# A change to a kernel

A Trainium2 kernel in raw Bass. Each change is traced through the code before it is run; then its result is given, and at the end why.

## The inputs

The reference program's inputs, by name, type and shape:

~~~text
x: float32 [4, 256, 128]
ctx_1024: float32 [4, 256, 128]
mask_Bx1xSxS2_fk1: float32 [4, 1, 256, 256]
mask_Bx1xSxS2_bf1: bool [4, 1, 256, 256]
L0_attn_w_q: float32 [128, 16, 64]
L0_attn_w_k: float32 [128, 16, 64]
L0_attn_w_v: float32 [128, 16, 64]
L0_attn_w_o: float32 [128, 16, 64]
L0_xattn_Wq: float32 [128, 128]
L0_xattn_Wk: float32 [128, 128]
L0_xattn_Wv: float32 [128, 128]
L0_ffn_rhs: float32 [128, 128]
L1_attn_in_proj_w: float32 [512, 128]
L1_attn_conv_w: float32 [256, 1, 4]
L1_attn_conv_b: float32 [256]
L1_attn_x_proj_w: float32 [40, 256]
L1_attn_dt_proj_w: float32 [256, 8]
L1_attn_dt_proj_b: float32 [256]
L1_attn_A_log: float32 [256, 16]
L1_attn_D: float32 [256]
L1_attn_out_proj_w: float32 [128, 256]
L1_attn_conv_b_w: float32 [256, 1, 4]
L1_attn_conv_b_b: float32 [256]
L1_attn_x_proj_b_w: float32 [40, 256]
L1_attn_dt_proj_b_w: float32 [256, 8]
L1_attn_dt_proj_b_b: float32 [256]
L1_attn_A_b_log: float32 [256, 16]
L1_attn_D_b: float32 [256]
L1_xattn_wq: float32 [128, 128]
L1_xattn_bq: float32 [128]
L1_xattn_wk: float32 [128, 128]
L1_xattn_bk: float32 [128]
L1_xattn_wv: float32 [128, 128]
L1_xattn_bv: float32 [128]
L1_xattn_wo: float32 [128, 128]
L1_xattn_bo: float32 [128]
L1_ffn_ln_gamma: float32 [128]
L1_ffn_ln_beta: float32 [128]
L1_ffn_fc1_q: int32 [128, 512]
L1_ffn_fc1_scales: float32 [1, 512]
L1_ffn_fc1_bias: float32 [512]
L1_ffn_fc2_q: int32 [512, 128]
L1_ffn_fc2_scales: float32 [4, 128]
L1_ffn_fc2_bias: float32 [128]
L2_attn_Wq: float32 [128, 128]
L2_attn_Wk: float32 [128, 128]
L2_attn_Wv: float32 [128, 128]
L2_attn_Wg: float32 [128, 128]
L2_attn_Wgk1: float32 [128, 16]
L2_attn_Wgk2: float32 [16, 128]
L2_attn_bgk2: float32 [128]
L2_attn_gamma: float32 [128]
L2_attn_beta: float32 [128]
L2_attn_Wout: float32 [128, 128]
L2_xattn_Wsym: float32 [1, 64]
L2_xattn_Wq: float32 [192, 128]
L2_xattn_bq: float32 [128]
L2_xattn_Wk: float32 [192, 128]
L2_xattn_bk: float32 [128]
L2_xattn_Wv: float32 [192, 128]
L2_xattn_bv: float32 [128]
L2_xattn_Wo: float32 [128, 128]
L2_xattn_bo: float32 [128]
L2_xattn_distance_scale: float32 [1]
L2_xattn_parity_strength: float32 [1]
L2_xattn_localization_length: float32 [1]
L2_ffn_router_w: float32 [8, 128]
L2_ffn_w_gate: float32 [8, 176, 128]
L2_ffn_w_up: float32 [8, 176, 128]
L2_ffn_w_down: float32 [8, 128, 176]
L3_attn_wq: float32 [128, 128]
L3_attn_bq: float32 [128]
L3_attn_wk: float32 [128, 128]
L3_attn_bk: float32 [128]
L3_attn_wv: float32 [128, 128]
L3_attn_bv: float32 [128]
L3_attn_wo: float32 [128, 128]
L3_attn_bo: float32 [128]
L3_attn_rot_cos: float32 [512, 4]
L3_attn_rot_sin: float32 [512, 4]
L3_xattn_Wq: float32 [128, 128]
L3_xattn_Wkv: float32 [16, 128]
L3_xattn_Wc: float32 [128, 128]
L3_ffn_wqkv: float32 [2, 128, 1536]
L3_ffn_q_scale: float32 [2, 64]
L3_ffn_k_scale: float32 [2, 64]
L3_ffn_wo: float32 [2, 512, 128]
L3_ffn_ln_g: float32 [2, 128]
L3_ffn_ln_b: float32 [2, 128]
L3_ffn_w1: float32 [2, 128, 682]
L3_ffn_b1: float32 [2, 682]
L3_ffn_w2: float32 [2, 341, 128]
L3_ffn_b2: float32 [2, 128]
~~~

## The kernel

This version passes the check below. Parts that the changes do not touch are left out, as marked.

~~~python
import math
from contextlib import ExitStack
import numpy as np
import concourse.bass as bass
from concourse import mybir
F32 = mybir.dt.float32
U32 = mybir.dt.uint32
U8 = mybir.dt.uint8
I32 = mybir.dt.int32
ACT = mybir.ActivationFunctionType
ALU = mybir.AluOpType
AX = mybir.AxisListType
P = 128
B = 4
S = 256
T = B * S
HALF = 512
# ... lines 18 to 22 left out
class Core:
# ... lines 24 to 38 left out
    def w(self, name):
        group, at, rows, n = self.fields[name]
        if group == "const":
            return self.const[0:rows, at:at + n]
        assert group == self.group, (group, self.group)
        return self.arena[self.stages.index(group) % 2][0:rows, at:at + n]
    def prefetch(self, sp, i):
        if i < len(self.stages):
            g = self.stages[i]
            sp.dma_start(self.arena[i % 2][:, 0:self.width(g)], self.dram["pack_" + g]).then_inc(self.loaded, 16)
# ... lines 49 to 65 left out
        self.eng, self.sem, self.n, self.reg, self.per = eng, sem, 0, None, 0
# ... lines 67 to 79 left out
def stream(K, tag, jobs, banks=8, dve_first=None, act_last=None, on_pool=None):
# ... lines 81 to 86 left out
    with ExitStack() as stack:
        sem = Sems(nc, stack, tag)
# ... lines 89 to 103 left out
        def _(act):
            for j, (eng, _, _, evacuate) in enumerate(jobs):
                if eng == "act":
                    act.wait_ge(product_done, j + 1)
                    evacuate(K.bank[j % banks]).then_inc(taken["act"], 1)
# ... lines 109 to 115 left out
        def _(dve):
# ... lines 117 to 119 left out
            for j, (eng, _, _, evacuate) in enumerate(jobs):
                if eng == "dve":
                    dve.wait_ge(product_done, j + 1)
                    evacuate(K.bank[j % banks]).then_inc(taken["dve"], 1)
def weights_wait(K, sp, tag):
    i = K.stages.index(tag)
    K.group = tag
    sp.wait_ge(K.loaded, 16 * (i + 1))
    if i == 0:
        sp.dma_start(K.ctx[:], K.dram["ctx"]).then_inc(K.late_in, 16)
    if i == 1:
        sp.wait_ge(K.late_in, 16)
    K.prefetch(sp, i + 1)
def weights_in(K, tag):
    with K.nc.Block() as block:
        @block.sync
        def _(sp):
            weights_wait(K, sp, tag)
def add_and_norm(K, tag, products=None, bias=None, y=None, add=None):
    nc, x = K.nc, K.x
    with ExitStack() as stack:
        sem = Sems(nc, stack, tag)
# ... lines 142 to 163 left out
        def _(act):
# ... lines 165 to 168 left out
            for h in range(2):
                act.wait_ge(var_done, h + 1)
                nc.scalar.activation(inv_std[:, h], K.bank[4 + h][:], ACT.Ln, bias=K.w("eps")).then_inc(logged, 1)
# ... lines 172 to 191 left out
def attention(K, tag, H, DH, q, k, v, outT, mask, masked_from, batches=B):
# ... lines 193 to 195 left out
    NU, NB, NT = len(units), 4, 2
    TURN, VALUES = 3, 4
    ident = K.w("ident")
# ... lines 199 to 201 left out
    with ExitStack() as stack:
        sem = Sems(nc, stack, tag)
        def sb(name, shape, dt=F32):
            return stack.enter_context(nc.sbuf_tensor(f"{tag}_{name}", shape, dt))
# ... lines 206 to 209 left out
        mask_ready, scores_done, max_done, exp_done = (sem(n) for n in ("mask_ready", "scores_done", "max_done",
# ... lines 211 to 215 left out
        scores_bank, turned_bank, out_bank = K.bank[0:4], K.bank[4:6], K.bank[6:8]
# ... lines 217 to 219 left out
        def _(pe):
            def scores(i):
                b, g = units[i]
                banks = scores_bank[2 * (i % 2):2 * (i % 2) + 2]
                if i >= 2:
                    pe.wait_ge(exp_done, 2 * (i - 1))
                for sc in range(2):
                    for side in range(2):
                        at = b * S + sc * P
                        nc.tensor.matmul(banks[side][:, columns[sc]], head(q[:, g, at:at + P], side),
                                         head(k[:, g, b * S:b * S + keys[sc].stop], side), start=(sc == 0), stop=False,
                                         skip_group_check=True)
                for side in range(2):
                    for sc in range(2):
                        lo = masked_from[sc]
                        last = nc.tensor.matmul(banks[side][:, columns[sc].start + lo:columns[sc].stop], K.ident_bf,
                                                mask_bf[:, sc, lo:keys[sc].stop], start=False, stop=(sc == 1),
                                                skip_group_check=True)
# ... lines 238 to 271 left out
        def _(act):
            def exponentials(i, side):
                act.wait_ge(max_done, 2 * i + side + 1)
                if i >= NB:
                    act.wait_ge(turned, 2 * (i - NB) + 2)
                for sc in range(2):
                    last = nc.scalar.activation(probs[:, i % NB, side, columns[sc]],
                                                scores_bank[2 * (i % 2) + side][:, columns[sc]], ACT.Exp,
                                                bias=negmax[:, i % NB, side, sc:sc + 1],
                                                accum_out=sums[:, i % NB, side, sc:sc + 1])
                last.then_inc(exp_done, 1)
            def take(i):
# ... lines 284 to 286 left out
                nc.scalar.activation(probsT[:, i % NT, 1], turned_bank[1][:, 0:WIDTH], ACT.Copy).then_inc(taken[1], 1)
# ... lines 288 to 294 left out
        def _(dve):
            nc.vector.tensor_copy(mask_bf[:], mask).then_inc(mask_ready, 1)
            def maximum(i, side):
# ... lines 298 to 302 left out
                last.then_inc(max_done, 1)
            def reciprocal(i):
                dve.wait_ge(exp_done, 2 * i + 2)
# ... lines 306 to 329 left out
        def _(pool):
            for i in range(NU):
                pool.wait_ge(recip_done, i + 1)
                for sc in range(2):
                    part = probs[:, i % NB, :, columns[sc]]
                    last = nc.gpsimd.tensor_tensor(part, part, rsum[:, i % NB, :, sc:sc + 1].to_broadcast(
# ... lines 336 to 338 left out
H8, DH8, NG8 = 16, 8, 4
ROWS8 = 48
SLOTS_Q = {0: (slice(0, 3),), 1: (slice(3, 5),), 2: (slice(5, 6),)}
SLOTS_K = {0: (slice(0, 4, 3), slice(5, 6)), 1: (slice(1, 5, 3),), 2: (slice(2, 3),)}
SHIFT = 3
def narrow_constants(K):
# ... lines 345 to 354 stand in the diff
    K.v_heads = sb("v_heads", [P, 2 * B, NG8, 4, 32])
    K.shiftsT, K.nothing = sb("shiftsT", [P, 2, 2, 2, 64], BF16), sb("nothing", [P, 8])
def clear_head_buffers(K, pool, cleared):
    nc = K.nc
    nc.gpsimd.memset(K.nothing[:], 0.0)
    nc.gpsimd.memset(K.shiftsT[:], 0.0)
    nc.gpsimd.memset(K.v_heads[:], 0.0).then_inc(cleared, 1)
    pool.wait_ge(cleared, 1)
    for j in range(NG8):
        at = DH8 * ((j + 2) % NG8)
        nc.gpsimd.memset(K.v_heads[:, :, j, :, at:at + DH8], 1.0)
def attention8(K, tag, q, k, v, out, mask=None, maskT=None, by_feature=False):
    nc = K.nc
    masked = mask is not None
    NP, NQ, LEAD = 2 * NG8 * B, NG8 * B, 6
    SPB = 2 * NG8
    GATHER_AT, SUMS_AT, WARM = SPB + 3, SPB + 5, 4
    with ExitStack() as stack:
        def sb(name, shape, dt=F32):
            return stack.enter_context(nc.sbuf_tensor(f"{tag}_{name}", shape, dt))
# ... lines 375 to 377 left out
        rows = sb("rows", [P, 2 * NG8, B, 2, S], BF16)
        top = sb("top", [P, 4, 2, 2, 2])
        shift_left = sb("shift_left", [P, 2, 8])
        shifts = sb("shifts", [P, 2, S], BF16)
        probs = [sb("probs0", [P, 4, HALF]), sb("probs1", [P, 4, HALF]), rest[:].rearrange("p n (i s) -> p (n i) s", i=2)]
        gathered, inv = sb("gathered", [P, HALF]), sb("inv", [P, S])
# ... lines 384 to 397 stand in the diff
        shifted_done, exp_done, pv_done = sem("shifted_done"), sem("exp_done"), sem("pv_done")
        out_gathered, sums_done, sums_logged, inverted, scaled, out_done = (
            sem(n) for n in ("out_gathered", "sums_done", "sums_logged", "inverted", "scaled", "out_done"))
        block = stack.enter_context(nc.Block())
        scores_bank, shifted_bank, shifts_bank, out_bank = K.bank[0:2], K.bank[2:6], K.bank[6], K.bank[7]
        KEYS, QUERIES = 0, 1
        pieces = [(b, n) for b in range(B) for n in (KEYS, QUERIES)]
        source = (k, q)
        def piece(i, part=None):
            b, n = pieces[i]
            at = tokens(b)
            return source[n][:, at] if part is None else parts[n][:, part, at]
        def left(i):
            b, n = pieces[i]
            return rest[:, n, tokens(b)]
        def side_rows(side):
# ... lines 414 to 421 stand in the diff
                if b >= 1:
                    sp.wait_ge(rows_in[b - 1], 16 * 2)
                count = 0
                for part, ready in ((0, rounded), (1, rounded2), (2, split)):
                    for n in (KEYS, QUERIES):
                        sp.wait_ge(ready, 2 * b + n + 1)
                        src = parts[n][:, part, tokens(b)]
                        for at in (SLOTS_K, SLOTS_Q)[n][part]:
                            dst = slots[at, :, :, b, n].rearrange("s d h t -> (d h) s t")
                            sp.dma_start(dst, src.unsqueeze(1).to_broadcast([P, dst.shape[1], S])).then_inc(stored[b], 16)
                            count += 1
                sp.wait_ge(stored[b], 16 * count)
                for side in range(2):
# ... lines 435 to 446 stand in the diff
            def row(n, side, p, c=None):
                quad, t = divmod(p, 2)
                b, j = divmod(quad, NG8)
                at = rows[side_rows(side), 4 * t + j, b, n, :]
                return at if c is None else at[:, c * P:(c + 1) * P]
            def scores(p):
                if p % SPB == 0:
                    pe.wait_ge(rows_in[p // SPB], 16 * 2)
                for side in range(2):
                    if 2 * p + side >= 2:
                        pe.wait_ge(max_done, 2 * p + side - 1)
                    for c in range(2):
                        last = nc.tensor.matmul(scores_bank[side][:, c * S:(c + 1) * S], row(QUERIES, side, p, c),
                                                row(KEYS, side, p), start=True, stop=True)
                    last.then_inc(scores_done, 1)
            def turn_shifts(n):
# ... lines 463 to 465 left out
                if 2 * n - 2 > SUMS_AT:
                    pe.wait_ge(sums_logged, (2 * n - 2 - SUMS_AT) // SPB + 1)
                for c in range(2):
                    last = nc.tensor.matmul(shifts_bank[:, c * P:(c + 1) * P],
                                            K.shiftsT[:, n % 2, c].rearrange("p s r -> p (s r)"),
                                            K.ident_bf, start=True, stop=True)
                last.then_inc(shifts_done, 1)
            def shifted(p):
                n, t = divmod(p, 2)
                b, j = divmod(n, NG8)
                if t == 0:
# ... lines 477 to 506 stand in the diff
                    pe.wait_ge(values_ready, 1)
                if c == 0:
                    pe.wait_ge(exp_done, 4 * (n + 1))
                    if j == 0 and b >= 1:
                        pe.wait_ge(out_gathered, b)
                region = slice((j // 2) * S, (j // 2 + 1) * S)
                for col in range(4):
                    side, t = divmod(col, 2)
                    last = nc.tensor.matmul(out_bank[32 * col:32 * col + 32, region], K.v_heads[:, 2 * b + c, j, col, :],
                                            probs[n % 3][:, 2 * t + side, c * S:(c + 1) * S],
                                            start=(j == 0 and c == 0), stop=(j % 2 == 1 and c == 1),
                                            skip_group_check=True)
                last.then_inc(pv_done, 1)
            def sums(b):
                pe.wait_ge(out_gathered, b + 1)
                pe.wait_ge(shifts_taken, min(NQ, (SPB * b + SUMS_AT - 1) // 2 + 2))
# ... lines 523 to 526 left out
            for p in range(-LEAD, NP + 3):
                if p + LEAD < NP:
                    scores(p + LEAD)
                if 0 <= p < NP:
# ... lines 531 to 533 left out
                if p % 2 == 1 and p >= 3 and (p - 3) // 2 % NG8 > 0:
                    values((p - 3) // 2, 0)
                if p % 2 == 0 and p >= 4:
                    n = (p - 4) // 2
                    for c in (0, 1) if n % NG8 == 0 else (1,):
                        values(n, c)
                if p >= SUMS_AT and (p - SUMS_AT) % SPB == 0:
                    sums((p - SUMS_AT) // SPB)
            sums(B - 1)
        @block.scalar
        def _(act):
            nc.scalar.preload_act_table_set(LN_EXP)
            for b in range(B):
                for i in (2 * b, 2 * b + 1):
                    nc.scalar.activation(piece(i, 0), piece(i), ACT.Copy).then_inc(rounded, 1)
# ... lines 549 to 566 stand in the diff
                    act.wait_ge(shifted_done, 4 * (n - 1))
                nc.scalar.activation(shifts[:, n % 2], shifts_bank[:, 0:S], ACT.Copy).then_inc(shifts_taken, 1)
            def exponential(u):
                n, at = divmod(u, 4)
                act.wait_ge(shifted_done, u + 1)
                if n >= 3 and at == 0:
                    act.wait_ge(pv_done, 2 * (n - 2))
                if masked and n == 1 and at == 0:
                    act.wait_ge(mask_split, B)
                if n == 2 and at == 0:
                    act.wait_ge(split, 2 * B)
                nc.scalar.activation(probs[n % 3][:, at], shifted_bank[at][:], ACT.Exp).then_inc(exp_done, 1)
            def gather(b):
                act.wait_ge(pv_done, 2 * NG8 * (b + 1))
                if b >= 1:
                    act.wait_ge(out_done, b)
                nc.scalar.activation(gathered[:], out_bank[:], ACT.Copy).then_inc(out_gathered, 1)
# ... lines 584 to 590 left out
            take_shifts(0)
            for p in range(NP):
                if p % 2 == 1 and p // 2 + 1 < NQ:
                    take_shifts(p // 2 + 1)
                if p > SPB and p % SPB == GATHER_AT % SPB:
                    gather((p - GATHER_AT) // SPB)
                if p > SUMS_AT and (p - 1 - SUMS_AT) % SPB == 0:
# ... lines 598 to 606 stand in the diff
        def _(pool):
            for j in range(NG8):
                last = nc.gpsimd.tensor_copy(K.v_heads[:, :, j, :, DH8 * j:DH8 * j + DH8],
                                             v[:].rearrange("p c (g j d) -> p c g j d", j=NG8, d=DH8)[:, :, :, j])
            last.then_inc(values_ready, 1)
            if masked:
                for b in range(B):
                    pool.wait_ge(mask_rounded, b + 1)
                    nc.gpsimd.tensor_tensor(mask_rest[:, b], flat_mask(b), mask_parts[:, 0, b], ALU.subtract
                                            ).then_inc(mask_less, 1)
                for b in range(B):
                    pool.wait_ge(mask_rounded2, b + 1)
                    nc.gpsimd.tensor_tensor(mask_parts[:, 2, b], mask_rest[:, b], mask_parts[:, 1, b], ALU.subtract
                                            ).then_inc(mask_split, 1)
            own = 0
            for n in range(NQ):
                peak = top[:, n % 4]
                part = [K.shiftsT[:, n % 2].rearrange("p c s r -> p c s r")[:, :, :, i:i + SHIFT + 1:SHIFT].rearrange(
# ... lines 625 to 627 left out
                pool.wait_ge(max_done, 4 * (n + 1))
                if n >= 2:
                    pool.wait_ge(shifts_done, n - 1)
                nc.gpsimd.tensor_tensor(part[0], peak, zero, ALU.add).then_inc(pool_own, 1)
                pool.wait_ge(pool_own, own + 1)
                nc.gpsimd.tensor_tensor(rest8, peak, part[0], ALU.subtract).then_inc(pool_own, 1)
                pool.wait_ge(pool_own, own + 2)
                nc.gpsimd.tensor_tensor(part[1], rest8, zero, ALU.add).then_inc(pool_own, 1)
                pool.wait_ge(pool_own, own + 3)
                nc.gpsimd.tensor_tensor(part[2], rest8, part[1], ALU.subtract).then_inc(shifts_split, 1)
                own += 3
        @block.vector
        def _(dve):
# ... lines 641 to 645 left out
                    dve.wait_ge(rounded2, i + 1)
                    nc.vector.tensor_tensor(piece(i, 2), left(i), piece(i, 1), ALU.subtract).then_inc(split, 1)
            def maximum(u):
                n, at = divmod(u, 4)
                b = n // NG8
                t, side = divmod(at, 2)
                dve.wait_ge(scores_done, u + 1)
# ... lines 653 to 662 stand in the diff
                    last = nc.vector.tensor_reduce(top[:, n % 4, t, :, side],
                                                   scores_bank[side][:].rearrange("p (c m) -> p c m", c=2), AX.X, ALU.max)
                last.then_inc(max_done, 1)
            def normalise(b):
                first, last = gathered[:, 0:S], gathered[:, S:2 * S]
                dve.wait_ge(inverted, b + 1)
                nc.vector.scalar_tensor_tensor(out=first, in0=first, scalar=K.w("first_rows"), in1=inv[:],
# ... lines 670 to 678 left out
            for p in range(-LEAD, NP):
                if p + LEAD < NP:
                    for side in range(2):
                        maximum(2 * (p + LEAD) + side)
                if p > SUMS_AT and (p - 2 - SUMS_AT) % SPB == 0:
                    normalise((p - 2 - SUMS_AT) // SPB)
# ... lines 685 to 687 left out
def copy_job(K, eng, rows, n, pairs, dst):
    def evacuate(bank):
        src = bank[0:rows, 0:n]
        if eng == "act":
            return K.nc.scalar.activation(dst, src, ACT.Copy)
# ... lines 693 to 697 left out
def L0_attn(K):
# ... lines 699 to 702 left out
    with ExitStack() as stack:
        outT = stack.enter_context(nc.sbuf_tensor("L0_attn_outT", [P, NG, T], F32))
        with ExitStack() as inner:
# ... lines 706 to 719 left out
            attention(K, "L0_attn_core", H, DH, q, k, v, outT,
                      mask=K.w("L0_attn.causal").rearrange("p (c m) -> p c m", c=2), masked_from=(0, P))
        add_and_norm(K, "L0_attn_norm", lambda h: [(K.w("L0_attn.wo")[:, g * P:(g + 1) * P],
                                                    outT[:, g, h * HALF:(h + 1) * HALF]) for g in range(NG)])
def L0_xattn(K):
# ... lines 725 to 728 left out
    with ExitStack() as stack:
        def sb(name, shape):
            return stack.enter_context(nc.sbuf_tensor(f"L0_xattn_{name}", shape, F32))
# ... lines 732 to 734 left out
        with ExitStack() as inner:
# ... lines 736 to 756 left out
            def _(act):
                for c4 in range(2):
                    act.wait_ge(product_done, 4 + c4 + 1)
                    nc.scalar.activation(v[:, 4 * c4:4 * c4 + 4, :], K.bank[2 * c4][:].rearrange(
                        "p (c d) -> p c d", c=4), ACT.Copy).then_inc(v_taken, 1)
            @block.vector
            def _(dve):
                chain = Chain(dve, own)
                for i, (_, _, _, cos, sin, dst) in enumerate(sides):
                    for h in range(2):
# ... lines 767 to 770 left out
                        part = [turned[:, h, j].rearrange("p (b s) -> p b s", b=2) for j in range(2)]
# ... lines 772 to 790 left out
def L0_ffn(K):
    nc, x = K.nc, K.x
    weights_in(K, "L0_ffn")
    ident = K.w("ident")
    with ExitStack() as stack:
        def sb(name, shape):
            return stack.enter_context(nc.sbuf_tensor(f"L0_ffn_{name}", shape, F32))
# ... lines 798 to 843 left out
def L1_attn(K):
    nc, x = K.nc, K.x
    weights_in(K, "L1_attn")
    ident = K.w("ident")
    W = lambda n: K.w("L1_attn." + n)
    batches = lambda ap: ap.rearrange("p (b s) -> p b s", b=B)
    with ExitStack() as stack:
        def sb(name, shape, scope=stack, dtype=F32):
            return scope.enter_context(nc.sbuf_tensor(f"L1_attn_{name}", shape, dtype))
# ... lines 853 to 856 left out
        A = [sb(f"A{d}", [P, 2, DC * D_STATE]) for d in range(2)]
# ... lines 858 to 861 left out
        with ExitStack() as prep:
# ... lines 863 to 928 left out
            with ExitStack() as inner:
# ... lines 930 to 932 left out
                def part_rows(eng, chain, d):
                    part = [rows[d][32 * p:32 * (p + 1), :] for p in range(3)]
# ... lines 935 to 942 left out
                def _(act):
# ... lines 944 to 946 left out
                    for d in range(2):
                        chain.link(nc.scalar.activation(soft[d][:], dt[d][:], ACT.Abs))
                        chain.link(nc.scalar.activation(soft[d][:], soft[d][:], ACT.Exp, scale=-1.0))
                        for c in range(DC):
                            nc.scalar.activation(soft[d][:, c], soft[d][:, c], ACT.Ln, bias=1.0).then_inc(soft_done, 1)
# ... lines 952 to 989 left out
        with ExitStack() as loops:
# ... lines 991 to 993 left out
            with ExitStack() as inner:
# ... lines 995 to 998 left out
                def _(pe):
                    pe.wait_ge(cleared, 1)
                    for j in range(4):
                        last = nc.tensor.matmul(K.bank[4 + j][:], ident, z[:, 0, 0], start=False, stop=True,
                                                skip_group_check=True)
# ... lines 1004 to 1014 left out
def scan_states(K, A, dt, after_dt, udt, rows, mirrored, select, half_guard, r, w, state, z, copied):
    nc = K.nc
    ident = K.w("ident")
# ... lines 1018 to 1021 left out
    two = lambda ap: ap.rearrange("p (b s) -> p b s", b=2)
    a_bank, B_bank, C_bank, y_bank = K.bank[0:2], K.bank[2], K.bank[3], K.bank[4:8]
    with ExitStack() as stack:
        sem = Sems(nc, stack, "L1_attn_scan")
# ... lines 1026 to 1065 left out
        def _(act):
# ... lines 1067 to 1077 left out
            def tanh(g):
# ... lines 1079 to 1081 left out
                for c in range(DC):
                    at = c * D_STATE + n
                    last = nc.scalar.activation(r[:, g % NS, c], after_dt[d][:, c, tokens(half)], ACT.Tanh,
                                                bias=half_guard[:], scale=A[d][:, 1, at:at + 1])
                last.then_inc(tanh_done, 1)
            def ratio(g):
                act.wait_ge(tanh_done, g + 1)
                nc.scalar.activation(r[:, g % NS], r[:, g % NS], ACT.Copy, scale=0.5, bias=0.5).then_inc(r_done, 1)
            def copy_C(g):
# ... lines 1091 to 1093 left out
                nc.scalar.activation(copied[:, g // 2 % 2], C_bank[:], ACT.Copy).then_inc(C_copied, 1)
# ... lines 1095 to 1146 left out
def head_jobs(K, pairs, bias, dst, scale, eng="dve"):
# ... lines 1148 to 1165 left out
def L1_xattn(K):
# ... lines 1167 to 1169 left out
    with ExitStack() as stack:
        def sb(name, shape, dt=F32):
            return stack.enter_context(nc.sbuf_tensor(f"L1_xattn_{name}", shape, dt))
        q, k, v = sb("q", [P, 1, T]), sb("k", [P, 1, T]), sb("v", [P, 2 * B, P])
        mask, maskT = sb("mask", [P, 2 * B, S]), sb("maskT", [P, 2 * B, S])
        outT = sb("outT", [P, T])
        sem = Sems(nc, stack, "L1_xattn_mask")
        mask_in, cleared = sem("in"), sem("cleared")
        with nc.Block() as block:
            @block.sync
            def _(sp):
                sp.dma_start(mask[:], K.dram["mask_added"]).then_inc(mask_in, 16)
                sp.dma_start(maskT[:], K.dram["mask_addedT"]).then_inc(mask_in, 16)
                weights_wait(K, sp, "L1_xattn")
# ... lines 1184 to 1197 left out
def norm_core(K, tag, src, dst, scale=None, shift=None):
    nc = K.nc
    with ExitStack() as stack:
        sem = Sems(nc, stack, tag)
# ... lines 1202 to 1216 left out
        def _(act):
# ... lines 1218 to 1221 left out
            for h in range(2):
                act.wait_ge(var_done, h + 1)
                nc.scalar.activation(inv_std[:, h], K.bank[4 + h][:], ACT.Ln, bias=K.w("eps")).then_inc(logged, 1)
# ... lines 1225 to 1236 left out
def L1_ffn(K):
# ... lines 1238 to 1242 left out
    with ExitStack() as stack:
        def sb(name, shape, dt=F32):
            return stack.enter_context(nc.sbuf_tensor(f"L1_ffn_{name}", shape, dt))
# ... lines 1246 to 1248 left out
        with ExitStack() as inner:
# ... lines 1250 to 1253 left out
            def _(sp):
                sp.dma_start(w1q[:], K.dram["fc1_q"]).then_inc(in_, 16)
                sp.dma_start(w2q[:], K.dram["fc2_q"]).then_inc(in_, 16)
# ... lines 1257 to 1265 left out
        for m in range(NF):
            for h in range(2):
                jobs.append(("act", P, [(0, HALF, [(w1[:, m * P:(m + 1) * P], halves(n)[h])])],
                             lambda bank, m=m, h=h: nc.scalar.activation(
                                 y[:, m, h * HALF:(h + 1) * HALF], bank[:], ACT.Silu,
                                 bias=W("fc1_bias")[:, m:m + 1], scale=W("fc1_scales")[:, m:m + 1])))
# ... lines 1272 to 1277 left out
def L2_attn(K):
# ... lines 1279 to 1282 left out
    with ExitStack() as stack:
        def sb(name, shape):
            return stack.enter_context(nc.sbuf_tensor(f"L2_attn_{name}", shape, F32))
# ... lines 1286 to 1295 left out
        with ExitStack() as inner:
# ... lines 1297 to 1301 left out
            def _(act):
# ... lines 1303 to 1305 left out
                nc.scalar.activation(o[:], o[:], ACT.Ln, bias=1.0).then_inc(soft_done, 1)
# ... lines 1307 to 1315 left out
        with ExitStack() as inner:
# ... lines 1317 to 1322 left out
            def _(pe):
                for i in range(DH8):
                    for name, bank, done, read in (("wk_spread", 0, keys_done, kv_done),
# ... lines 1326 to 1331 left out
                        last.then_inc(done, 1)
# ... lines 1333 to 1365 left out
        add_and_norm(K, "L2_attn_norm", lambda h: [(W("wout"), halves(o)[h])])
def L2_xattn(K):
    nc, x, ctx = K.nc, K.x, K.ctx
    W = lambda n: K.w("L2_xattn." + n)
    with ExitStack() as stack:
        def sb(name, shape, dt=F32):
# ... lines 1372 to 1381 stand in the diff
            @block.sync
            def _(sp):
                sp.dma_start(keep[:], K.dram["mask_kept"]).then_inc(mask_in, 16)
                sp.dma_start(keepT[:], K.dram["mask_keptT"]).then_inc(mask_in, 16)
                weights_wait(K, sp, "L2_xattn")
        with nc.Block() as block:
            @block.scalar
            def _(act):
                nc.scalar.activation(near[:], W("localization_length"), ACT.Exp, scale=-1.0).then_inc(near_done, 1)
            @block.vector
            def _(dve):
                nc.vector.tensor_scalar(sym[:], W("odd"), W("wsym"), None, ALU.mult)
        def make_masks(dve):
            chain = Chain(dve, own)
            bf = bias[:].rearrange("p c s -> p (c s)")
# ... lines 1397 to 1400 left out
            chain.link(nc.vector.scalar_tensor_tensor(out=bf, in0=W("distance"), scalar=near[:], in1=bf,
# ... lines 1402 to 1404 left out
            for m, kept in ((maskT, keepT), (mask, keep)):
                chain.link(nc.vector.tensor_scalar(m[:], kept[:], 1.0, -MASKED, ALU.subtract, ALU.mult))
                for b in range(B):
                    mb = m[:, 2 * b:2 * b + 2, :]
                    nc.vector.tensor_tensor(mb, mb, bias[:], ALU.add)
        def group(w, src):
            return lambda g, h: [(W(w)[:, g * P:(g + 1) * P], halves(src)[h]),
                                 (W(w + "_sym")[:, g * P:(g + 1) * P], sym[:])]
        stream(K, "L2_xattn_qkv",
               interleave(head_jobs(K, group("wk", ctx), W("bk"), k, 1.0, "act"),
                          head_jobs(K, group("wq", x), W("bq"), q, 1 / math.sqrt(DH8)))
# ... lines 1416 to 1421 stand in the diff
    nc, x = K.nc, K.x
    weights_in(K, "L2_ffn")
    W = lambda n: K.w("L2_ffn." + n)
    E, M = 8, 8 * 176 // P
    ident = K.w("ident")
    with ExitStack() as stack:
        def sb(name, shape, dt=F32):
            return stack.enter_context(nc.sbuf_tensor(f"L2_ffn_{name}", shape, dt))
# ... lines 1430 to 1439 left out
        with ExitStack() as inner:
            sem = Sems(nc, inner, "L2_ffn_route")
            own, shifted, exp_done, cleared = sem("dve_own"), sem("shifted"), sem("exp_done"), sem("cleared")
            block = inner.enter_context(nc.Block())
            @block.scalar
            def _(act):
                act.wait_ge(shifted, 1)
                nc.scalar.activation(probs[:], probs[:], ACT.Exp).then_inc(exp_done, 1)
            @block.vector
            def _(dve):
# ... lines 1450 to 1454 left out
                dve.wait_ge(exp_done, 1)
# ... lines 1456 to 1476 left out
                part = [parts[:, :, p, 0:E] for p in range(3)]
# ... lines 1478 to 1534 left out
def regroup(K, tag, sources, wide, compact, slots):
# ... lines 1536 to 1538 left out
    with ExitStack() as stack:
        sem = Sems(nc, stack, tag)
# ... lines 1541 to 1572 left out
        def _(sp):
            for at, n in enumerate("qkv"):
                for side in range(2):
                    sp.wait_ge(taken[side], 8 * (at + 1))
# ... lines 1577 to 1579 left out
            for n in "qkv":
                sp.wait_ge(stored[n], 16 * 4)
                sp.dma_start(compact[n], slots[n].rearrange("h d t -> (h d) t" if n == "v" else "h d t -> d h t")
                             ).then_inc(compacted, 16)
            sp.wait_ge(compacted, 16 * 3)
def L3_attn(K):
# ... lines 1586 to 1588 left out
    ident = K.w("ident")
    with ExitStack() as stack:
        def sb(name, shape):
            return stack.enter_context(nc.sbuf_tensor(f"L3_attn_{name}", shape, F32))
# ... lines 1593 to 1636 left out
def L3_xattn(K):
# ... lines 1638 to 1640 left out
    ident = K.w("ident")
    KV = P + DH8
    with ExitStack() as stack:
        def sb(name, shape, dt=F32):
            return stack.enter_context(nc.sbuf_tensor(f"L3_xattn_{name}", shape, dt))
        q, k, v = sb("q", [P, 1, T]), sb("k", [P, 1, T]), sb("v", [P, 2 * B, P])
        outT = sb("outT", [P, T])
        with ExitStack() as prep:
            def sbp(name, shape, dt=F32):
                return prep.enter_context(nc.sbuf_tensor(f"L3_xattn_{name}", shape, dt))
# ... lines 1651 to 1710 left out
def add_to_x(K, tag, products, bias=None):
# ... lines 1712 to 1717 left out
def L3_ffn(K, layer):
# ... lines 1719 to 1722 left out
    HM = 3
    weights_in(K, tag)
    W = lambda n: K.w(f"{tag}.{n}")
    with ExitStack() as stack:
        def sb(name, shape, scope=stack):
            return scope.enter_context(nc.sbuf_tensor(f"{tag}_{name}", shape, F32))
# ... lines 1729 to 1737 left out
        with ExitStack() as attn:
            q, k = sb("q", [P, NG, T], attn), sb("k", [P, NG, T], attn)
            v = sb("v", [P, 2 * B, H * DH], attn)
            with ExitStack() as inner:
# ... lines 1742 to 1748 left out
                part = sb("part", [P, 4, 2, HALF], inner)
# ... lines 1750 to 1839 left out
            attention(K, tag + "_core", H, DH, q, k, v, outT,
                      mask=K.w("band").rearrange("p (c m) -> p c m", c=2), masked_from=(0, 0))
# ... lines 1842 to 1845 left out
        with ExitStack() as ff:
# ... lines 1847 to 1849 left out
            stream(K, tag + "_gates", [
                ("act", P, [(0, HALF, [(w1(HM + m), halves(shifted)[h])])],
                 lambda bank, m=m, h=h: nc.scalar.activation(gelu[:, m, at(h)], bank[:], ACT.Gelu,
                                                             bias=W("b1")[:, HM + m:HM + m + 1]))
# ... lines 1854 to 1867 left out
def decoder(nc, dram, fields, stages):
    with ExitStack() as stack:
        K = Core(nc, stack, dram, fields, stages)
        io = stack.enter_context(nc.semaphore("io"))
        Sems.start(nc)
        with nc.Block() as block:
            @block.sync
            def _(sp):
                sp.dma_start(K.x[:], dram["x"]).then_inc(io, 16)
                K.prefetch(sp, 0)
                sp.dma_start(K.const[:], dram["pack_const"]).then_inc(io, 16)
                sp.wait_ge(io, 32)
# ... lines 1880 to 1882 left out
        with nc.Block() as block:
            @block.sync
            def _(sp):
                sp.dma_start(dram["out"], K.x[:]).then_inc(io, 16)
                sp.wait_ge(io, 48)
def constants():
    f = np.float32
# ... lines 1890 to 1895 stand in the diff
         "first_rows": np.where(row % 32 < 16, 1, 0).astype(f), "last_rows": np.where(row % 32 < 16, 0, 1).astype(f),
         "sums_of_first": np.where((row == col[:, 0:P] + 16) & (col[:, 0:P] % 32 < 16), 1, 0).astype(f),
         "sums_of_last": np.where((row == col[:, 0:P] - 16) & (col[:, 0:P] % 32 >= 16), 1, 0).astype(f),
         "head_sum": np.kron(np.eye(2, dtype=f), np.ones((64, 64), f)), "guard": np.full((P, 1), -math.log(GUARD), f)}
    c["band"] = np.concatenate([np.where((col <= row + sc * P) & (col >= row + sc * P - 64), 0, MASKED).astype(f)
                                for sc in range(2)], 1)
# ... lines 1902 to 1904 left out
    freqs = (t[:, None] * inv_freq[None, :]).astype(np.float64)
# ... lines 1906 to 1908 left out
    for side, sc in (("q", scale), ("k", f(1.0) / scale)):
        for n, fn, sg in (("cos", np.cos, 1), ("sin", np.sin, sign)):
            one = np.concatenate([fn(freqs).astype(f) * sc] * 2, 1) * sg
            c[f"{n}_l{side}"] = np.tile(one.astype(f), (1, 2)).T
    return c
def padded_heads(w):
    k = w.shape[0]
    wide = np.zeros((k, NG8, 4, 32), w.dtype)
    wide[:, :, :, :DH8] = w.reshape(k, NG8, 4, DH8)
    return wide.reshape(k, NG8 * P)
def retention_constants():
# ... lines 1920 to 1925 left out
    angle = (pos[:, None] * freqs[None, :]).astype(np.float64)
    sign = np.tile(np.array([-1, 1], f), half)[:, None]
    c = {}
    for side, sc in (("q", scale), ("k", f(1.0) / scale)):
# ... lines 1930 to 1940 left out
def parameters(i):
# ... lines 1942 to 1944 left out
    row, col = np.arange(P)[:, None], np.arange(S)[None, :]
# ... lines 1946 to 2008 left out
    for n, a in angles.items():
        row = np.zeros(32, np.float32)
# ... lines 2011 to 2054 left out
        at = sum(b.shape[1] for b in packs[group])
# ... lines 2056 to 2079 left out
~~~

## The check

Each version is built for the chip and then run in the instruction-level simulator with its race detector on. The run must end, and the outputs must be finite and agree with the reference within bounds. A version can fail by a data race, a semaphore race, a deadlock, NaN or inf, wrong values, a read of memory that it has not written, or a refusal by the build. The simulator fills memory that was never written with NaN and refuses most reads of bytes that still belong to an earlier tile. The race detector takes semaphore waits and drains, with what follows from them, as order. Queue order serves between TensorE's matmuls and transposes, except in the row-tile case below; on another engine it does not order a compute instruction's write after an earlier compute instruction's read, whatever the distance. It also counts as data races, when nothing orders them, two engines on one PSUM bank and 32-partition quadrant, reads included; two matmuls from different row tiles of one tiling mode into one bank and quadrant; and two Pool instructions in which different Q7 cores both read or both write the same 16 partitions, the cores being counted from each operand's start partition. A wait on an engine's compute instruction covers its earlier compute instructions. Most reads of SBUF or PSUM bytes last written under another tensor's name are refused, padding included.

## Change 1, to the kernel above

~~~diff
--- before.py
+++ after.py
@@ -345,10 +345,12 @@
     nc = K.nc
     sb = lambda name, shape, dt=F32: K.stack.enter_context(nc.sbuf_tensor(name, shape, dt))
     K.ident_bf, K.minus_rows = sb("ident_bf", [P, P], BF16)[:], sb("minus_rows", [P, 2, P], BF16)
+    K.three_parts = sb("three_parts", [P, 32], BF16)
     with nc.Block() as block:
         @block.vector
         def _(dve):
             nc.vector.tensor_copy(K.ident_bf, K.w("ident"))
+            nc.vector.tensor_copy(K.three_parts[:], K.w("three_parts"))
             nc.vector.tensor_copy(K.minus_rows[:].rearrange("p t c -> p (t c)"), K.w("minus_rows"))
 def head_buffers(K):
     sb = lambda name, shape, dt=F32: K.stack.enter_context(K.nc.sbuf_tensor(name, shape, dt))
@@ -384,14 +386,16 @@
         if masked:
             mask_parts = sb("mask_parts", [P, 3, B, HALF], BF16)
             mask_rest = probs[1]
-            logits = sb("logits", [P, 2, S])
+            mask_tiles = sb("mask_tiles", [96, 4, B, HALF], BF16)
+            logits = k.rearrange("p (i c s) -> p i c s", i=2, c=2)
             flat_mask = lambda b: maskT[:, 2 * b:2 * b + 2, :].rearrange("p c s -> p (c s)")
         sem = Sems(nc, stack, tag)
         rounded, less, rounded2, split = sem("rounded"), sem("less"), sem("rounded2"), sem("split")
         mask_rounded, mask_less, mask_rounded2, mask_split = (sem("mask_" + n) for n in ("rounded", "less", "rounded2",
                                                                                          "split"))
         stored, rows_in = [sem(f"stored{b}") for b in range(B)], [sem(f"rows_in{b}") for b in range(B)]
-        values_ready, written, preloaded = sem("values_ready"), sem("written"), sem("preloaded")
+        values_ready = sem("values_ready")
+        tiles_in = [sem("first_mask_tiles_in"), sem("mask_tiles_in")]
         scores_done, max_done = sem("scores_done"), sem("max_done")
         pool_own, shifts_split, shifts_done, shifts_taken = (sem(n) for n in ("pool_own", "shifts_split", "shifts_done",
                                                                               "shifts_taken"))
@@ -414,8 +418,6 @@
             return slice(64 * side, 64 * side + ROWS8)
         def tokens(b):
             return slice(b * S, (b + 1) * S)
-        def preloads(side):
-            return masked and side == 1
         @block.sync
         def _(sp):
             for b in range(B):
@@ -435,12 +437,15 @@
                     sp.dma_start(rows[side_rows(side), :, b].rearrange("p h n t -> p h (n t)"),
                                  slots[:, :, 8 * side:8 * side + 8, b].rearrange("s d h n t -> (s d) h (n t)")
                                  ).then_inc(rows_in[b], 16)
+                if masked and b < 2:
+                    sp.wait_ge(mask_split, (1, B)[b])
+                    which = (slice(0, 1), slice(1, B))[b]
+                    for tile in range(4):
+                        for part in range(3):
+                            sp.dma_start(mask_tiles[32 * part:32 * part + 32, tile, which],
+                                         mask_parts[32 * tile:32 * tile + 32, part, which]).then_inc(tiles_in[b], 16)
         @block.tensor
         def _(pe):
-            if masked:
-                for at in (1, 3):
-                    last = nc.tensor.matmul(shifted_bank[at][:], K.w("ident"), K.x[:, 0:HALF], start=True, stop=True)
-                last.then_inc(written, 1)
             pe.wait_ge(split, 2)
             for _ in range(WARM):
                 nc.tensor.matmul(out_bank[:], K.w("ident"), K.x[:, 0:HALF], start=True, stop=True)
@@ -477,30 +482,27 @@
                     pe.wait_ge(shifts_taken, n + 1)
                 if p >= 2:
                     pe.wait_ge(exp_done, 2 * (p - 2) + 2)
-                if masked:
-                    pe.wait_ge(preloaded, p + 1)
                 banks = shifted_bank[2 * t:2 * t + 2]
                 for c in range(2):
                     for side in range(2):
                         nc.tensor.matmul(banks[side][:, c * S:(c + 1) * S], row(KEYS, side, p, c), row(QUERIES, side, p),
-                                         start=(not masked or c == 0) and not preloads(side), stop=False,
+                                         start=not masked or c == 0, stop=False,
                                          skip_group_check=True)
                     for side in range(2):
-                        done = not masked or preloads(side)
                         last = nc.tensor.matmul(banks[side][:, c * S:(c + 1) * S], K.minus_rows[side_rows(side), t],
-                                                shifts[side_rows(side), n % 2, :], start=False, stop=done,
+                                                shifts[side_rows(side), n % 2, :], start=False, stop=not masked,
                                                 skip_group_check=True)
-                        if c == 1 and done and not masked:
+                        if c == 1 and not masked:
                             last.then_inc(shifted_done, 1)
                 if masked:
-                    if p % SPB == 0:
-                        pe.wait_ge(mask_split, b + 1)
-                    for c in range(2):
-                        for part in range(3):
-                            last = nc.tensor.matmul(banks[0][:, c * S:(c + 1) * S], K.ident_bf,
-                                                    mask_parts[:, part, b, c * S:(c + 1) * S], start=False,
-                                                    stop=(part == 2), skip_group_check=True)
-                    last.then_inc(shifted_done, 2)
+                    if p in (0, SPB):
+                        pe.wait_ge(tiles_in[b], 16 * 12)
+                    for side in range(2):
+                        for tile in range(4):
+                            last = nc.tensor.matmul(banks[side][32 * tile:32 * tile + 32, :], K.three_parts[0:96],
+                                                    mask_tiles[0:96, tile, b], start=False, stop=True,
+                                                    skip_group_check=True)
+                        last.then_inc(shifted_done, 1)
             def values(n, c):
                 b, j = divmod(n, NG8)
                 if n == 0 and c == 0:
@@ -549,18 +551,12 @@
                 for i in (2 * b, 2 * b + 1):
                     act.wait_ge(less, i + 1)
                     nc.scalar.activation(piece(i, 1), left(i), ACT.Copy).then_inc(rounded2, 1)
-            def preload(p):
-                n, t = divmod(p, 2)
-                nc.scalar.activation(shifted_bank[2 * t + 1][:], flat_mask(n // NG8), ACT.Copy).then_inc(preloaded, 1)
             if masked:
                 for b in range(B):
                     nc.scalar.activation(mask_parts[:, 0, b], flat_mask(b), ACT.Copy).then_inc(mask_rounded, 1)
                 for b in range(B):
                     act.wait_ge(mask_less, b + 1)
                     nc.scalar.activation(mask_parts[:, 1, b], mask_rest[:, b], ACT.Copy).then_inc(mask_rounded2, 1)
-                act.wait_ge(written, 1)
-                preload(0)
-                preload(1)
             def take_shifts(n):
                 act.wait_ge(shifts_done, n + 1)
                 if n >= 2:
@@ -598,9 +594,6 @@
                     invert_sums((p - 1 - SUMS_AT) // SPB)
                 for side in range(2):
                     exponential(2 * p + side)
-                if masked and p + 2 < NP:
-                    act.wait_ge(exp_done, 2 * p + 2)
-                    preload(p + 2)
             gather(B - 1)
             invert_sums(B - 1)
         @block.gpsimd
@@ -653,10 +646,10 @@
                 if n >= 4 and at == 0:
                     dve.wait_ge(shifts_split, n - 3)
                 if masked:
-                    if u >= 1:
-                        dve.wait_ge(max_done, u)
+                    if u >= 2:
+                        dve.wait_ge(max_done, u - 1)
                     for c in range(2):
-                        last = nc.vector.tensor_tensor_reduce(logits[:, c], scores_bank[side][:, c * S:(c + 1) * S],
+                        last = nc.vector.tensor_tensor_reduce(logits[:, u % 2, c], scores_bank[side][:, c * S:(c + 1) * S],
                                                               mask[:, 2 * b + c, :], 1.0, MASKED, ALU.add, ALU.max,
                                                               accum_out=top[:, n % 4, t, c, side:side + 1])
                 else:
@@ -1372,10 +1365,11 @@
             return stack.enter_context(nc.sbuf_tensor(f"L2_xattn_{name}", shape, dt))
         q, k, v = sb("q", [P, 1, T]), sb("k", [P, 1, T]), sb("v", [P, 2 * B, P])
         outT = sb("outT", [P, T])
-        mask, keep = sb("mask", [P, 2 * B, S]), sb("keep", [P, 2 * B, S], U8)
-        maskT, keepT = sb("maskT", [P, 2 * B, S]), sb("keepT", [P, 2 * B, S], U8)
-        bias, near = sb("bias", [P, 2, S]), sb("near", [P, 1])
-        sym = sb("sym", [P, 2 * S])
+        mask, maskT = sb("mask", [P, 2 * B, S]), sb("maskT", [P, 2 * B, S])
+        prep = ExitStack()
+        keep, keepT, bias, near, sym = (prep.enter_context(nc.sbuf_tensor(f"L2_xattn_{name}", shape, dt)) for name, shape, dt in (
+            ("keep", [P, 2 * B, S], U8), ("keepT", [P, 2 * B, S], U8), ("bias", [P, 2, S], F32), ("near", [P, 1], F32),
+            ("sym", [P, 2 * S], F32)))
         sem = Sems(nc, stack, "L2_xattn_mask")
         mask_in, near_done, own, sym_done = sem("mask_in"), sem("near_done"), sem("dve_own"), sem("sym_done")
         with nc.Block() as block:
@@ -1416,6 +1410,7 @@
                + value_jobs(K, lambda c: [(ctx[:, c * P:(c + 1) * P], W("wv")),
                                           (sym[:, (c % 2) * P:(c % 2 + 1) * P], W("wv_sym"))], W("bv"), v),
                dve_first=make_masks)
+        prep.close()
         attention8(K, "L2_xattn_core", q[:, 0], k[:, 0], v, outT, mask, maskT)
         add_and_norm(K, "L2_xattn_norm", lambda h: [(W("wo"), halves(outT)[h])], bias=W("bo"))
 def L2_ffn(K):
@@ -1890,6 +1885,7 @@
     row, col = np.arange(P)[:, None], np.arange(S)[None, :]
     c = {"ident": np.eye(P, dtype=f), "average": np.full((P, P), 1 / P, f),
          "centre": np.eye(P, dtype=f) - np.full((P, P), 1 / P, f),
+         "three_parts": np.where((row % 32 == col[:, 0:32]) & (row < 96), 1, 0).astype(f),
          "eps": np.full((P, 1), EPS, f), "ones_row": np.ones((1, P), f),
          "minus_rows": np.concatenate([np.repeat(np.where(np.arange(P) % 64 // 3 == t, -1, 0).astype(f)[:, None], P, 1)
                                        for t in range(2)], 1),
~~~

### Trace

1. The diff, in order.
 - `narrow_constants`: new SBUF `K.three_parts` [128,32] BF16, filled by a VectorE copy.
 - Masked buffers: new `mask_tiles` [96,4,4,512] BF16. `logits` becomes a view of `k`.
 - Semaphores: `written` and `preloaded` go; `tiles_in` (two) comes. `preloads` goes.
 - SP: 12 SBUF-to-SBUF DMAs after `rows_in` for b=0 and b=1.
 - PE: the two opening matmuls go. In `shifted`, start/stop flags change and the mask product is done by four 32-column matmuls per side.
 - ACT: `preload` and its `exp_done` wait go.
 - DVE: `logits` slot `u % 2`, with the wait lowered to `max_done >= u-1`.
 - L2_xattn: `keep, keepT, bias, near, sym` move to `prep`, closed before `attention8`.
 - Constants: `three_parts`, 32 columns.

2. `three_parts`. `row % 32 == col[:, 0:32]` and `row < 96` broadcast (128,1) with (1,32) to (128,32), matching `[P, 32]`. Rows m, m+32 and m+64 hold 1 in column m; rows 96 to 127 hold 0. The copy sits in the same block as that of `ident_bf`, which other blocks read later. 0 and 1 are exact in BF16.

3. DMA contents. `mask_tiles[32*part:32*part+32, tile, which] <- mask_parts[32*tile:32*tile+32, part, which]`. For b=0 both sides are [32,1,512]; for b=1, [32,3,512]. Both are BF16, so SP's hardware DGE is asked for no cast. Partitions move through dim 0 only. Parts 0, 1, 2 fill partitions 0-31, 32-63, 64-95, which is all that `mask_tiles[0:96]` reads.

4. Are the DMA sources finished? `mask_split` reaches 1 when Pool has written part 2 of batch 0. Pool first waited `mask_rounded2 >= 1`, which ACT raises on part 1. ACT reached that after `mask_less`, itself after `mask_rounded` (part 0). So `sp.wait_ge(mask_split, 1)` covers all three parts of batch 0, and `>= 4` covers batches 1 to 3. Each of the two sets has its own semaphore and 12 DMAs: 192 = `16 * 12`. The Trainium skill's DMA page warns that a partial count proves nothing; here the wait asks for the whole sum, which only all 12 completions make.

5. Can SP's new wait close a cycle? SP sends `rows_in[0]` before it waits. `mask_split` needs Pool's value copies and ACT's rounding. ACT's rounding needs `less`, and DVE's printed split waits only on `rounded2`. ACT's mask work comes before `take_shifts(0)`, and Pool's before its `max_done` loop. Nothing there awaits PE or a later `rows_in`. SP at b=1 then waits for 4 and goes on to batches 2 and 3. No cycle.

6. PE's tile wait. `if p in (0, SPB)`: SPB = 8. p=0 gives n=0, b=0. p=8 gives n=4, b=1, so `tiles_in[1]`. p=16 and p=24 (b=2, 3) read regions carried by `tiles_in[1]`, already waited for on PE. While PE reads batch 0, the later DMAs write batches 1:4 of the same tile, at other bytes of the row.

7. Accumulation. p=0, side 0: at c=0 `start=not masked or c == 0` is true, clears the bank's bits on four quadrants and writes columns 0:256. The `minus_rows` matmul adds there. At c=1 start is false; the bits at 256:512 are clear, so the matmul overwrites, and the next adds. Then tile 0..3, start false, adds over all 512 columns, one quadrant each. Does any start clear a sum still open? The next start in this bank is at p+2. Side 1 now has the same pattern in its own bank, so the lost preload is no longer needed as a base.

8. Value. Output row 32*tile+m gets the sum of `mask_parts[32*tile+m, part, b, :]` over three parts, which rebuilds `maskT`. Columns are `(c s)` in `flat_mask`, as in `banks[side][:, c*S:(c+1)*S]`. Side 1 formerly took the FP32 mask; three BF16 parts carry up to 24 bits, and side 0 already used those parts.

9. Operand legality. Stationary [96,32] and moving [96,512] are BF16 in SBUF, both starting at partition 0. Outputs start at partitions 0/32/64/96, the column positions that the Trainium skill's TensorE page allows; 512 FP32 columns fill one bank. Row tiles: earlier matmuls into `banks[side]` use 48 rows at 64*side, one row tile per bank. The 96-row operands do not fit a 64-row tile, so they belong to another tiling mode at row position 0. No two different row tiles of one mode share a bank and quadrant.

10. Counts and bank reuse. `shifted_done` rises on tile 3 of side 0, then of side 1: 2p+1, 2p+2. `exponential(u)` waits u+1 and reads `shifted_bank[u % 4]`, the side just finished. PE then works on the other side's bank. It returns to this bank at p+2 after `exp_done >= 2*p+2`, which covers both reads of p. At the last p=31, the wait is 60, the units through p=29. ACT is no longer a writer of these banks, so the removed waits on `written`, `preloaded` and ACT's own `exp_done` guarded nothing that remains. For `probs[n % 3]`, n>=3 still waits `pv_done`; `probs[1]` as `mask_rest` still waits `mask_split >= 4`.

11. `logits` over `k`: is `k` still being read? It is [128,1024], and "p (i c s)" with i=c=2 gives s=256. Printed readers are ACT's `piece(i, 0)` copy and the subtraction raising `less`, whose lines are left out. DVE queue order does not order a write after a read, so semaphores are needed. ACT waits `less >= i+1` before raising `rounded2`, and DVE waits `rounded2 >= i+1` before its split, up to i=7, ahead of `maximum(0)`. That reaches back through every `less` and every earlier ACT copy. Later key reads use `parts`, `slots` and `rows`. The tensor's name remains `k`.

12. Slot reuse. u=0 writes slot 0, u=1 slot 1 without a wait. u=2 waits `max_done >= 1`, which is u=0 done. u=127 waits 126, which is u=125 done. Does the weaker wait expose `top`? Units u and u-1 write different (t, side) elements; u-16 is far behind the counter, and Pool's reads are held by `shifts_split`. Each instruction has one PSUM input and one SBUF input.

13. `prep`. After it is entered, only semaphores go on `stack`; `mask` and `maskT` were allocated before. The close comes after `stream`, whose matmuls read `sym` and whose `make_masks` reads `keep`, `keepT`, `bias` and `near`. The later lines use none of these. `attention8` runs in a new block, and other freed `inner` stacks are reused across the same kind of boundary. `mask_tiles` is written by DMA before every read, so old bytes are not read through it.

14. Space. `mask_tiles` adds 16384 bytes per partition and `logits` returns 2048. In L2_xattn `prep` returns about 8196, leaving growth near 6 KiB. L1_xattn grows 14 KiB, though it lacked those 8 KiB of helpers. The arena and constant widths are left out, so no total can be formed.

15. Weighing. No fault was found. The riskiest new access is DVE writing `logits` into `k`, closed by `dve.wait_ge(rounded2, i + 1)` behind `act.wait_ge(less, i + 1)`. Next is PE reading `mask_tiles`, closed by `pe.wait_ge(tiles_in[b], 16 * 12)`. The residual doubt is the unformed SBUF total, a build refusal if it were over. The forecast is that the version passes.

Verdict before the run: it passes the check (chance of passing: 84 in 100).

### Result

The version passed the check. It also gave the right result on a Trainium2 chip.

## Why change 1 passed

A near version failed with a data race:

~~~text
RaceCondition: Serialization hazard (Pool instruction with Q7 core 6 writing SBUF partitions 96-111 then Pool instruction with Q7 core 0 writing SBUF partitions 96-111): the earlier instruction is Pool instruction #186 and engine Pool is only synchronized with Pool instructions through #182 when the current instruction issues; two Q7 cores both reading, or both writing, the same 16 SBUF partitions at the same time can corrupt data and hang the Pool engine (seen on trn2 hardware). Make the Pool engine wait for the earlier instruction's completion before it issues the current one.
Earlier instruction:
[cut]
~~~

From that version to this one:

~~~diff
--- before.py
+++ after.py
@@ -387,5 +387,5 @@
             mask_parts = sb("mask_parts", [P, 3, B, HALF], BF16)
             mask_rest = probs[1]
-            mask_tiles = sb("mask_tiles", [P, 4, B, HALF], BF16)
+            mask_tiles = sb("mask_tiles", [96, 4, B, HALF], BF16)
             logits = k.rearrange("p (i c s) -> p i c s", i=2, c=2)
             flat_mask = lambda b: maskT[:, 2 * b:2 * b + 2, :].rearrange("p c s -> p (c s)")
@@ -500,6 +500,6 @@
                     for side in range(2):
                         for tile in range(4):
-                            last = nc.tensor.matmul(banks[side][32 * tile:32 * tile + 32, :], K.three_parts[:],
-                                                    mask_tiles[:, tile, b], start=False, stop=True,
+                            last = nc.tensor.matmul(banks[side][32 * tile:32 * tile + 32, :], K.three_parts[0:96],
+                                                    mask_tiles[0:96, tile, b], start=False, stop=True,
                                                     skip_group_check=True)
                         last.then_inc(shifted_done, 1)
@@ -604,5 +604,4 @@
             last.then_inc(values_ready, 1)
             if masked:
-                nc.gpsimd.memset(mask_tiles[96:, :], 0.0)
                 for b in range(B):
                     pool.wait_ge(mask_rounded, b + 1)
~~~

The change could most easily have broken on the fourth 32-partition group of `mask_tiles`. The twelve DMAs per set fill only partitions 0 to 95, since `part` takes 0, 1 and 2. This version allocates `[96, 4, B, HALF]` and multiplies `K.three_parts[0:96]` by `mask_tiles[0:96, tile, b]`, so PE reads only what the DMAs wrote, and nothing needs clearing.

The near version read all 128 partitions and cleared the rest with `nc.gpsimd.memset(mask_tiles[96:, :], 0.0)`. That operand starts at partition 96, so Q7 core 0, counted from the operand's start, writes partitions 96-111. The message has core 6 writing those partitions in an earlier Pool instruction, as an operand starting at partition 0 gives. That earlier one is likely the last `nc.gpsimd.tensor_copy(K.v_heads...` just above; the message does not name it in code. Its `.then_inc(values_ready, 1)` is awaited by PE, and no Pool wait stands before the memset.

The deciding rule comes from the message and the stated check: two Pool instructions in which different Q7 cores write the same 16 partitions need a completion wait or an explicit drain between them. Without the memset, Pool has no new instruction here.

PE reads the tiles only after `pe.wait_ge(tiles_in[b], 16 * 12)`.

The trace in hindsight. The forecast was right. Step 3 decided it: the three parts fill partitions 0-95, "which is all that `mask_tiles[0:96]` reads". With step 4's count of 12 DMAs, 16 * 12 = 192, it closes the real risk. The trace did not say that this also spares Pool an added instruction; the Pool hazard never came up.

One example in step 12 is false: with `NP` = 32 there are 64 units, so no u=127 exists; the last, u=63, waits for 62, which is u=61 done, and the conclusion about slot reuse stands. Steps 11 and 14 met left-out lines: step 11 inferred from the `less` wait that the hidden subtraction had read `k`, and step 14 left the SBUF total open. The result settles both: the build found space, and the race detector accepted `logits` over `k`. The chip run gave the right result as well.

To carry over. When a change fills only part of a tile's partitions, check that the reader's partition range matches what is written. If a Pool memset starting at a later partition clears the rest, check for a Pool wait on any earlier Pool instruction whose other cores wrote those partitions.
